# A change to a kernel

A Trainium2 kernel in Tile for eight cores. Each change is traced through the code before it is run; then its result is given, and at the end why.

## The kernel

This version passes the check below. Parts that the changes do not touch are left out, as marked.

~~~python
import math
import ml_dtypes
import numpy as np
import concourse.bass as bass
from concourse import mybir
from concourse.libnrt import PhysicalAddress, get_dma_mask_from_physical, logical_to_physical_core_id
BF = mybir.dt.bfloat16
FH = mybir.dt.float16
F32 = mybir.dt.float32
U32 = mybir.dt.uint32
A = mybir.AluOpType
AF = mybir.ActivationFunctionType
AX = mybir.AxisListType
ORDER = """
pe_warm bn1 bn0 silu0 ba0 ba1 expw csh rsa csl csb_ rsb pe_wfree mp.a idb mr.a x32_ xh0 xh1 qkg_ m1.a pT0 pT1 hT0 hT1 A.k xl_ raw.k sq.k m2.k A.q01
m1.k red.k A.q00 raw.q01 cnt_ ad.k pow.k px_ raw.q00 m1.q01 m2.q01 sq.q01 A.q10 hb1 sq.q00 red.q01 Av hb2 raw.q10 red.q00 pwv_ pow.q01 ev A.q11 eps.k
rn.k wvT_ sqa.q10 pow.q00 pw.1 eps.q01 rn.q01 ad.q01 M.0 m2.q00 qn.q01 eps.q00 rn.q00 w16.1 m1.q00 raw.q11 qnv.k pw.0 Me.0 pow.q10 m1.q11 w16.0 C.q01
sqa.q11 m2.q11 M.1 T.q01 base.0 eps.q10 rn.q10 ad.q11 ad.q00 pow.q11 C.k Me.1 m1.q10 rp.ga T.k wrf_ U.1 m2.q10 qn.q00 re.ga eps.q11 rn.q11 rs.ga S.02
ad.q10 S.03 th.02 rt.ga mp.b qn.q11 ru.ga C.q00 mr.b th.03 m1.b rp.gb T.q00 U.0 re.gb ex.03 rs.gb qn.q10 S.01 rt.gb ru.gb ex.02 C.q11 pm.03 S.00 T.q11
th.01 mk.03 C.q10 pm.02 base.1 th.00 pv1.03 T.q10 S.13 rc1.03 ex.00 dv1.03 pv0.03 mk.02 S.10 rc0.03 dv0.03 th.13 pv0.02 pm.00 pv1.02 ex.01 rc0.02 S.11
mk.00 dv0.02 rc1.02 th.11 dv1.02 pv1.00 rc1.00 pa.02 dv1.00 ex.11 aTv.02 pv0.00 pm.01 ex.13 pa.03 wo.02 rc0.00 mk.01 dv0.00 th.10 aTv.03 pa.00 pm.11
pv0.01 aT.00 pm.13 S.12 mk.11 ex.10 pv1.01 rc0.01 mk.13 dv0.01 wo.00 th.12 rc1.01 pm.10 pv1.13 dv1.01 wo.03 mk.10 ex.12 rc1.13 pa.01 dv1.13 aT.01
pm.12 pv0.10 silu_warm pv0.11 rc0.10 mk.12 dv0.10 wo.01 rc0.11 pv1.11 dv0.11 rc1.11 pv1.10 dv1.11 rc1.10 pv0.13 dv1.10 rc0.13 pa.10 dv0.13 aT.10 x1a.0
pa.13 x1b.0 pv1.12 aT.13 bn.0 wo.10 rc1.12 ba.0 dv1.12 pv0.12 rs.0 pa.11 rc0.12 dv0.12 wo.13 aT.11 xn.0 pa.12 tp.0 aT.12 wo.11 h2f.0 wo.12 h2.0 pl.0
x1a.1 la.0 tl.0 gu1.0 u.0 inh.0 l1.0 z1.0 z2.0 x1b.1 bn.1 gu0.0 si1.0 ba.1 ua.0 rs.1 ub.0 rup.0 mu1.0 xn.1 gu2.0 fb.0 si0.0 mx.0 fz.0 f2.0 fs.0 ix.0
w0.0 mu0.0 tp.1 si2.0 ws.0 gu3.0 no.0 h2f.1 fd.0 mu2.0 h2.1 pl.1 fm.0 si3.0 fr.0 ixf.0 gu2.1 mb.0 ma.0 tl.1 u.1 mc.0 mu3.0 la.1 w1.0 si2.1 inh.1 gu3.1
wt.0 ua.1 z1.1 l1.1 z2.1 mu2.1 pb0.0 ub.1 si3.1 rup.1 gu0.1 fb.1 f2.1 wb0.0 mx.1 fz.1 fs.1 ix.1 ixf.1 ma.1 mb.1 we0.0 mc.1 we1.0 pb1.0 si0.1 ld.0 w0.1
ws.1 dn0.0 wb1.0 no.1 w1.1 fd.1 dl.0 dn1.0 fm.1 we3.0 fr.1 db.0 wt.1 dn3.0 we2.0 mu0.1 pb0.1 dn2.0 mu3.1 wb0.1 pb1.1 we0.1 gu1.1 wb1.1 y1.0 y2.0 we3.1
dn0.1 send.0 si1.1 we2.1 ld.1 mu1.1 dn2.1 dl.1 db.1 we1.1 dn3.1 dn1.1 y1.1 y2.1 send.1
"""
def input_shard_spec():
    return {
        "L0_attn_hidden_states": (("core_a", "core_b", "hbm"), None, None),
        "L0_c": (("core_a", "core_b", "hbm"), None),
    }
def _tables():
    S, D, W = 256, 128, 128
    half = D // 2
    inv = 1.0 / 10000.0 ** (np.arange(half, dtype=np.float32) / half)
    ang = np.outer(np.arange(S, dtype=np.float32), inv)
    cos = np.concatenate([np.cos(ang), np.cos(ang)], -1)
    sin = np.concatenate([np.sin(ang), -np.sin(ang)], -1)
    tok = lambda t: t.reshape(2, 128, D).transpose(1, 0, 2).reshape(128, 2 * D)
    pos = np.arange(S)
    win = (np.abs(pos[:, None] - pos[None, :]) <= W).astype(np.float32)
    cnt = win.sum(-1)
    winp = win.reshape(2, 128, S).transpose(1, 0, 2).reshape(128, 2 * S)
    h = np.concatenate([tok(cos), tok(sin), np.eye(128, dtype=np.float32), winp], 1).astype(np.float16)
    f = np.concatenate(
        [
            np.broadcast_to(1.0 / cnt, (128, S)),
            (1.0 / cnt).reshape(2, 128).T,
            cnt.reshape(2, 128).T,
            np.broadcast_to(np.arange(8), (128, 8)),
            np.eye(128),
        ],
        1,
    ).astype(np.float32)
    return h, f
def kernel(tc, ins, outs):
    nc = tc.nc
    v, s, g_, pe, sp = nc.vector, nc.scalar, nc.gpsimd, nc.tensor, nc.sync
    out = outs[0]
    tab_h, tab_f = _tables()
    d_h = nc.inline_tensor(tab_h, name="tab_h")
    d_f = nc.inline_tensor(tab_f, name="tab_f")
    i = {k[3:]: a for k, a in ins.items()}
    import contextlib
    es = contextlib.ExitStack()
    with es:
        wp = es.enter_context(tc.sbuf_pool(name="w", bufs=1))
        cp = es.enter_context(tc.sbuf_pool(name="c", bufs=1))
        rp = es.enter_context(tc.sbuf_pool(name="r", bufs=2))
        ps = es.enter_context(tc.psum_pool(name="ps", bufs=1))
        def big(name):
            return ps.tile([128, 1024], F32, name=name, tag="big", bufs=2)
        def mid(name, dt=F32):
            return ps.tile([128, 512 if dt == F32 else 1024], dt, name=name, tag="mid", bufs=2)
        warm = wp.tile([128, 1], F32, name="warm")
        v.memset(warm[:], 0.0)
        idle = wp.tile([128, 512], BF, name="idle")
        v.memset(idle[:], 0.0)
        c_sb = wp.tile([128, 2], BF, name="c_sb")
        wk = wp.tile([128, 2, 512], BF, name="wk")
        tf = wp.tile([128, 396], F32, name="tf")
        qks = wp.tile([128, 2], BF, name="qks")
        x_sb = wp.tile([128, 2, 256], BF, name="x_sb")
        wmod_v = i["wmod"].rearrange("(p k) n -> p k n", k=2)
        wmod = wp.tile([128, 2, 1536], BF, name="wmod")
        th = wp.tile([128, 1152], FH, name="th")
        with tc.manual_schedule():
            s.dma_start(out=c_sb[:], in_=i["c"][0].rearrange("(p k) -> p k", k=2))
            s.dma_start(out=wk[:], in_=i["attn_wk"].rearrange("(k p) n -> p k n", p=128))
            s.activation(warm[:], warm[:], AF.Silu)
            sp.dma_start(out=x_sb[:], in_=i["attn_hidden_states"][0].rearrange("(t p) e -> p t e", p=128))
            sp.dma_start(out=wmod[:, :, 0:512], in_=wmod_v[:, :, 0:512])
            sp.dma_start(out=th[:, 0:640], in_=d_h[:, 0:640])
            sp.dma_start(out=qks[:, 0:1], in_=i["attn_query_scale"].rearrange("(p o) -> p o", o=1))
            sp.dma_start(out=qks[:, 1:2], in_=i["attn_key_scale"].rearrange("(p o) -> p o", o=1))
        wq = wp.tile([128, 2, 2048], BF, name="wq")
        wq_v = i["attn_wq"].rearrange("(k p) n -> p k n", p=128)
        wv = wp.tile([128, 2, 512], BF, name="wv")
        sp.dma_start(out=wq[:, :, 0:1024], in_=wq_v[:, :, 0:1024])
        sp.dma_start(out=wv[:], in_=i["attn_wv"].rearrange("(k p) n -> p k n", p=128))
        sp.dma_start(out=th[:, 640:1152], in_=d_h[:, 640:1152])
        sp.dma_start(out=tf[:], in_=d_f[:, :])
        sp.dma_start(out=wq[:, :, 1024:2048], in_=wq_v[:, :, 1024:2048])
        wo = wp.tile([128, 16, 256], BF, name="wo")
        sp.dma_start(out=wo[:], in_=i["attn_wo"].rearrange("(h p) n -> p h n", p=128))
        sp.dma_start(out=wmod[:, :, 512:1536], in_=wmod_v[:, :, 512:1536])
        wr = wp.tile([128, 2, 8], BF, name="wr")
        sp.dma_start(out=wr[:], in_=i["ffn_Wr"].rearrange("(k p) e -> p k e", p=128))
        temp = wp.tile([128, 1], BF, name="temp")
        sp.dma_start(out=temp[:], in_=i["ffn_temperature"].rearrange("(o p) -> o p", o=1).to_broadcast([128, 1]))
        wg = wp.tile([128, 8, 2, 256], BF, name="wg")
        wu = wp.tile([128, 8, 2, 256], BF, name="wu")
        wd = wp.tile([128, 8, 2, 256], BF, name="wd")
        gu_a = wp.tile([128, 2, 2, 128], BF, name="gu_a")
        gu_b = wp.tile([128, 2, 2, 256], BF, name="gu_b")
        g_.memset(gu_b[:], 0.0)
        d_a = wp.tile([128, 2, 2, 64], BF, name="d_a")
        d_b = wp.tile([128, 256], BF, name="d_b")
        ev = lambda n: i[n].rearrange("e (k p) f -> p e k f", p=128)
# ... lines 124 to 129 left out
        sp.dma_start(out=gu_b[0:64, 0], in_=i["ffn_Gb"].rearrange("e r f -> r e f"))
        sp.dma_start(out=gu_b[64:128, 1], in_=i["ffn_Ub"].rearrange("e r f -> r e f"))
        for e in range(2):
            sp.dma_start(out=d_a[:, e], in_=ev("ffn_Da")[:, e])
        sp.dma_start(out=d_b[:], in_=i["ffn_Db"].rearrange("e r d -> (e r) d"))
# ... lines 135 to 143 left out
        idb = wp.tile([128, 128], BF, name="idb")
        half_c = wp.tile([128, 8], F32, name="half_c")
        v.memset(half_c[:], 0.5)
        nhalf_c = wp.tile([128, 2], F32, name="nhalf_c")
        v.memset(nhalf_c[:], -0.5)
        u_bias = wp.tile([128, 1], F32, name="u_bias")
        v.memset(u_bias[:], (0.5 - 1.0 / math.e) / 0.6)
        T = {}
        def task(f):
            T[f.__name__] = f
            return f
        def reg(name, f):
            T[name] = f
        def pe_warm(n):
            b = big("b_warm")
            for _ in range(n):
                pe.matmul(b[:, 0:512], idle[:, 0:128], idle[:], start=True, stop=True)
        reg("pe_wfree", lambda: None)
        reg("pe_warm", lambda: pe_warm(9))
        cs = cp.tile([128, 2], F32, name="cs")
        cs_hl = cp.tile([128, 2, 2], BF, name="cs_hl")
        reg("silu0", lambda: s.activation(cs[:], c_sb[:], AF.Silu))
        reg("expw", lambda: s.activation(warm[:], warm[:], AF.Exp))
        reg("csh", lambda: v.tensor_copy(cs_hl[:, :, 0], cs[:]))
        reg("csl", lambda: v.tensor_tensor(cs_hl[:, :, 1], cs[:], cs_hl[:, :, 0], op=A.subtract))
        reg("idb", lambda: v.tensor_copy(idb[:], idh))
        def mod_cols(cols, name):
            n = len(cols)
            pm = mid("pm_" + name)
            for j, c0 in enumerate(cols):
                for k in range(2):
                    pe.matmul(pm[:, 2 * j : 2 * j + 2], wmod[:, k, c0 : c0 + 128], cs_hl[:, k, :], start=(k == 0), stop=(k == 1), skip_group_check=True)
            return pm
        def mod_cols2(pm, m):
            n = m.shape[1]
            v.tensor_reduce(m[:], pm[:, 0 : 2 * n].rearrange("p (n h) -> p n h", h=2), axis=AX.X, op=A.add)
        mA = cp.tile([128, 4], F32, name="mA")
        mB = cp.tile([128, 4], F32, name="mB")
        pm_ = {}
        def mod_tasks(n, m, cols):
            def p():
                pm_[n] = mod_cols(cols, n)
            reg("mp." + n, p)
            reg("mr." + n, lambda: mod_cols2(pm_[n], m))
            reg("m1." + n, lambda: v.tensor_scalar(m[:, 2:4], m[:, 2:4], 1.0, None, op0=A.add))
        mod_tasks("a", mA, [0, 128, 256, 384])
        mod_tasks("b", mB, [768, 896, 1024, 1152])
        mv1 = cp.tile([128, 2, 2], F32, name="mv1")
        st1 = cp.tile([128, 2, 6], F32, name="st1")
        rs1 = cp.tile([128, 2], F32, name="rs1")
        xh = cp.tile([128, 2, 256], FH, name="xh")
        hT = cp.tile([128, 2, 256], FH, name="hT")
        pT_ = {}
        for t in range(2):
            reg("bn%d" % t, lambda t=t: v.bn_stats(st1[:, t], x_sb[:, t]))
            reg("ba%d" % t, lambda t=t: v.bn_aggr(mv1[:, t], st1[:, t]))
            reg("xh%d" % t, lambda t=t: v.tensor_scalar(xh[:, t], x_sb[:, t], mv1[:, t, 0:1], rs1[:, t : t + 1], op0=A.subtract, op1=A.mult))
        reg("rsa", lambda: g_.tensor_scalar(rs1[:], mv1[:, :, 1], 1e-5, None, op0=A.add))
        reg("rsb", lambda: g_.tensor_tensor(rs1[:], rs1[:], nhalf_c[:, 0:2], op=A.pow))
        def pT(k):
            pT_[k] = mid("pTx", FH)
            for t in range(2):
                pe.transpose(pT_[k][:, t * 128 : t * 128 + 128], xh[:, t, k * 128 : k * 128 + 128], idh)
        reg("pT0", lambda: pT(0))
        reg("pT1", lambda: pT(1))
        reg("hT0", lambda: s.activation(hT[:, 0], pT_[0][:, 0:256], AF.Identity, bias=mA[:, 0:1], scale=mA[:, 2:3]))
        reg("hT1", lambda: v.tensor_scalar(hT[:, 1], pT_[1][:, 0:256], mA[:, 3:4], mA[:, 1:2], op0=A.mult, op1=A.add))
        x32 = cp.tile([128, 2, 256], F32, name="x32")
        xl = cp.tile([128, 2, 256], FH, name="xl")
        @task
        def x32_():
            for t in range(2):
                g_.tensor_scalar(x32[:, t], x_sb[:, t], mv1[:, t, 0:1], rs1[:, t : t + 1], op0=A.subtract, op1=A.mult)
        @task
        def xl_():
            g_.tensor_tensor(xl[:], x32[:], xh[:], op=A.subtract)
        qk_g = cp.tile([128, 1], F32, name="qk_g")
        cs_b = cp.tile([128, 4, 128], BF, name="cs_b")
        @task
        def qkg_():
            v.tensor_tensor(qk_g[:], qks[:, 0:1], qks[:, 1:2], op=A.mult)
        @task
        def csb_():
            v.tensor_copy(cs_b[:], cs_hl[:].rearrange("p k h -> p (k h)")[:, :, None].to_broadcast([128, 4, 128]))
        b_, raw_, sq_, m1_, m2_, ss_, nr_, rn_, qn_, pq_, T_ = ({} for _ in range(11))
        def chunk(c):
            cos8 = cos_t[:, :, None, :].to_broadcast([128, 2, 4, 128]) if c == "k" else cos_t[:, int(c[1])][:, None, :].to_broadcast([128, 8, 128])
            sin8 = sin_t[:, :, None, :].to_broadcast([128, 2, 4, 128]) if c == "k" else sin_t[:, int(c[1])][:, None, :].to_broadcast([128, 8, 128])
            shp = (lambda a: a[:].rearrange("p (t h) d -> p t h d", t=2)) if c == "k" else (lambda a: a[:])
            def A_():
                b = big("b_" + c)
                for n in range(2):
                    t = n if c == "k" else int(c[1])
                    w_ap = wk if c == "k" else wq[:, :, (2 * int(c[2]) + n) * 512 : (2 * int(c[2]) + n) * 512 + 512]
                    for k in range(2):
                        pe.matmul(b[:, n * 512 : n * 512 + 512], hT[:, k, t * 128 : t * 128 + 128], w_ap[:, k], start=(k == 0), stop=(k == 1))
                b_[c] = b
            def raw():
                raw_[c] = rp.tile([128, 8, 128], FH, name="raw", bufs=3)
                s.activation(raw_[c][:].rearrange("p h d -> p (h d)"), b_[c][:], AF.Copy)
            def sq():
                sq_[c] = rp.tile([128, 8, 128], F32, name="sq", bufs=2)
                s.activation(sq_[c][:], raw_[c][:], AF.Square)
            def sqa():
                j_ = rp.tile([128, 8, 128], BF, name="sqj", bufs=2)
                ss_[c] = rp.tile([128, 8], F32, name="ss", bufs=3)
                for h in range(8):
                    s.activation(j_[:, h], raw_[c][:, h], AF.Square, accum_out=ss_[c][:, h : h + 1])
            def m1():
                m1_[c] = rp.tile([128, 8, 128], FH, name="m1", bufs=4)
                v.tensor_tensor(shp(m1_[c]), shp(raw_[c]), cos8, op=A.mult)
            def m2():
                m2_[c] = rp.tile([128, 8, 128], FH, name="m2", bufs=3)
                v.tensor_tensor(shp(m2_[c]), shp(raw_[c]), sin8, op=A.mult)
            def ad():
                f1, f2 = m1_[c], m2_[c]
                v.tensor_tensor(f1[:, :, 0:64], f1[:, :, 0:64], f2[:, :, 64:128], op=A.add)
                v.tensor_tensor(f1[:, :, 64:128], f1[:, :, 64:128], f2[:, :, 0:64], op=A.add)
            def red():
                ss_[c] = rp.tile([128, 8], F32, name="ss", bufs=3)
                v.tensor_reduce(ss_[c][:], sq_[c][:], axis=AX.X, op=A.add)
            def pow_():
                nr_[c] = rp.tile([128, 8], F32, name="nr", bufs=3)
                g_.tensor_tensor(nr_[c][:], ss_[c][:], half_c[:], op=A.pow)
            def eps():
                v.tensor_scalar(nr_[c][:], nr_[c][:], 1e-6, None, op0=A.add)
            def rn():
                rn_[c] = rp.tile([128, 8], F32, name="rn", bufs=4)
                v.reciprocal(rn_[c][:], nr_[c][:])
            def qn():
                qn_[c] = rp.tile([128, 8, 128], FH, name="qn", bufs=3)
                g_.tensor_tensor(qn_[c][:], m1_[c][:], rn_[c][:][:, :, None].to_broadcast([128, 8, 128]), op=A.mult)
            def qnv():
                qn_[c] = rp.tile([128, 8, 128], FH, name="qn", bufs=3)
                for h in range(8):
                    v.tensor_scalar(qn_[c][:, h], m1_[c][:, h], rn_[c][:, h : h + 1], None, op0=A.mult)
            def C_():
                pq_[c] = mid("pq_" + c, FH)
                for h in range(8):
                    pe.transpose(pq_[c][:, h * 128 : h * 128 + 128], qn_[c][:, h, :], idh)
            def T__():
                T_[c] = cp.tile([128, 8, 128], FH, name="T_" + c)
                of = T_[c][:].rearrange("p h q -> p (h q)")
                if c == "k":
                    s.activation(of, pq_[c][:], AF.Copy, scale=qk_g[:])
                else:
                    v.tensor_copy(of, pq_[c][:])
            def Ta():
                T_[c] = cp.tile([128, 8, 128], FH, name="T_" + c)
                s.activation(T_[c][:].rearrange("p h q -> p (h q)"), pq_[c][:], AF.Copy)
            for nm, f in (("A", A_), ("raw", raw), ("sq", sq), ("sqa", sqa), ("m1", m1), ("m2", m2), ("ad", ad), ("red", red), ("pow", pow_), ("eps", eps), ("rn", rn), ("qn", qn), ("qnv", qnv), ("C", C_), ("T", T__), ("Ta", Ta)):
                reg(nm + "." + c, f)
        for c in ("k", "q00", "q01", "q10", "q11"):
            chunk(c)
        v1 = cp.tile([128, 2, 4, 130], FH, name="v1")
        w16 = cp.tile([128, 2, 4, 130], FH, name="w16")
        base = cp.tile([128, 2, 4, 128], F32, name="base")
        pw_ = {}
        @task
        def cnt_():
            g_.memset(v1[:, :, :, 128:129], 1.0)
            for t in range(2):
                g_.tensor_copy(w16[:, t, :, 128:129], cnt_col[:, t : t + 1][:, :, None].to_broadcast([128, 4, 1]))
        @task
        def Av():
            b = big("b_v")
            for t in range(2):
                for k in range(2):
                    pe.matmul(b[:, t * 512 : t * 512 + 512], hT[:, k, t * 128 : t * 128 + 128], wv[:, k], start=(k == 0), stop=(k == 1))
            b_["v"] = b
        @task
        def ev():
            s.activation(v1[:, :, :, 0:128], b_["v"][:].rearrange("p (t h d) -> p t h d", t=2, h=4), AF.Copy)
        def win_sum(t):
            def pw():
                pw_[t] = mid("pw%d" % t)
                for k in range(2):
                    pe.matmul(pw_[t][:], win[:, k, t * 128 : t * 128 + 128], v1[:, k, :, 0:128], start=(k == 0), stop=(k == 1))
            def w16f():
                s.activation(w16[:, t, :, 0:128], pw_[t][:].rearrange("p (h d) -> p h d", h=4), AF.Copy)
            def basef():
                g_.tensor_scalar(base[:, t], w16[:, t, :, 0:128], r0_col[:, t : t + 1], None, op0=A.mult)
            reg("pw.%d" % t, pw)
            reg("w16.%d" % t, w16f)
            reg("base.%d" % t, basef)
        win_sum(0)
        win_sum(1)
        hb = cp.tile([128, 2, 256], F32, name="hb")
        wvT = cp.tile([128, 4, 256], BF, name="wvT")
        M32 = cp.tile([128, 2, 256], F32, name="M32")
        pu_ = {}
        @task
        def px_():
            px = pu_["px"] = mid("px")
            for e in range(2):
                n = 0
                for src in (xh, xl):
                    for k in range(2):
                        pe.matmul(px[:, e * 256 : e * 256 + 256], src[:, k, e * 128 : e * 128 + 128], win[:, k, :], start=(n == 0), stop=(n == 3))
                        n += 1
        @task
        def hb1():
            v.tensor_tensor(hb[:], pu_["px"][:].rearrange("p (e q) -> p e q", e=2), r0_row[:, None, :].to_broadcast([128, 2, 256]), op=A.mult)
        @task
        def hb2():
            for e in range(2):
                g_.tensor_scalar(hb[:, e], hb[:, e], mA[:, 2 + e : 3 + e], mA[:, e : e + 1], op0=A.mult, op1=A.add)
        @task
        def pwv_():
            p = pu_["pwv"] = mid("pwv", BF)
            for k in range(2):
                for h in range(4):
                    pe.transpose(p[:, h * 256 + k * 128 : h * 256 + k * 128 + 128], wv[:, k, h * 128 : h * 128 + 128], idb[:])
        @task
        def wvT_():
            v.tensor_copy(wvT[:].rearrange("p h e -> p (h e)"), pu_["pwv"][:])
        def m_half(e):
            def M():
                pu_[e] = mid("pM")
                for h in range(16):
                    pe.matmul(pu_[e][:, 0:256], wvT[:, h // 4, e * 128 : e * 128 + 128], wo[:, h, :], start=(h == 0), stop=(h == 15))
            def Me():
                s.activation(M32[:, e], pu_[e][:, 0:256], AF.Copy)
            reg("M.%d" % e, M)
            reg("Me.%d" % e, Me)
        m_half(0)
        m_half(1)
        row = {}
        def mod_row(c0, name, parts):
            def p():
                pm = pu_[name] = mid("pr_" + name)
                for k in range(2):
                    for h in range(parts):
                        pe.matmul(pm[:, 0:256], cs_b[:, 2 * k + h, :], wmod[:, k, c0 : c0 + 256], start=(k == 0 and h == 0), stop=(k == 1 and h == parts - 1))
            r = row[name] = cp.tile([128, 256], F32, name="row_" + name)
            sg = cp.tile([128, 256], F32, name="sg_" + name)
            ab = cp.tile([128, 256], F32, name="ab_" + name)
            reg("rp." + name, p)
            reg("re." + name, lambda: s.activation(ab[:], pu_[name][:, 0:256], AF.Abs))
            reg("rs." + name, lambda: v.tensor_scalar(sg[:], pu_[name][:, 0:256], 0.0, 2.0, op0=A.is_ge, op1=A.mult))
            reg("rt." + name, lambda: v.tensor_scalar(sg[:], sg[:], -1.0, None, op0=A.add))
            reg("ru." + name, lambda: v.scalar_tensor_tensor(r[:], ab[:], 0.25, sg[:], op0=A.max, op1=A.mult))
        mod_row(512, "ga", 2)
        mod_row(1280, "gb", 1)
        rt = cp.tile([128, 1], F32, name="rt")
        wrf = cp.tile([128, 2, 8], F32, name="wrf")
        @task
        def wrf_():
            v.reciprocal(rt[:], temp[:])
            v.tensor_scalar(wrf[:], wr[:], rt[:], None, op0=A.mult)
        acc_, S_, t_, e_, p_, pv_, rsm_, dev_, pa_, aT_ = ({} for _ in range(10))
        def tok_tile(t):
            def U():
                acc_[t] = ps.tile([128, 512], F32, name="acc%d" % t, tag="acc", bufs=2)
                for e in range(2):
                    pe.matmul(acc_[t][:, 0:256], hb[:, e, t * 128 : t * 128 + 128], M32[:, e, :], start=(e == 0), stop=False, skip_group_check=True)
            reg("U.%d" % t, U)
        def unit(t, g):
            u = "%d%d" % (t, g)
            nq = "q%d%d" % (t, g // 2)
            def S():
                S_[u] = big("S")
                for k in range(2):
                    pe.matmul(S_[u][:, k * 512 : k * 512 + 512], T_["k"][:, k * 4 + g, :], T_[nq][:, (g % 2) * 4 : (g % 2) * 4 + 4, :], start=True, stop=True)
            def th_():
                t_[u] = rp.tile([128, 1024], F32, name="t32", bufs=5)
                s.activation(t_[u][:], S_[u][:], AF.Tanh, scale=1.0 / (50.0 * math.sqrt(128.0)))
            def ex():
                e_[u] = t_[u]
                s.activation(e_[u][:], t_[u][:], AF.Exp, scale=50.0)
            def pm():
                p_[u] = rp.tile([128, 2, 4, 128], FH, name="p16", bufs=5)
                v.tensor_scalar(p_[u][:].rearrange("p k h q -> p (k h q)"), e_[u][:], -1.0, None, op0=A.add)
            def mk():
                k = 1 - t
                a = p_[u][:, k]
                g_.affine_select(a, a, pattern=[[0, 4], [-1 if t else 1, 128]], compare_op=A.is_ge, fill=0.0, base=0, channel_multiplier=1 if t else -1)
            def pv(x):
                p = pv_[u, x] = mid("pv")
                pvv = p[:, 0:258].rearrange("p (h d) -> p h d", h=2)
                pe.matmul(pvv, idh, w16[:, t, g, 0:129][:, None, :].to_broadcast([128, 2, 129]), start=True, stop=False, skip_group_check=True)
                for k in (t, 1 - t):
                    for h in range(2):
                        pe.matmul(pvv[:, h, :], p_[u][:, k, 2 * x + h, :], v1[:, k, g, 0:129], start=False, stop=(k == 1 - t), skip_group_check=True)
            def rc(x):
                rsm_[u, x] = rp.tile([128, 2], F32, name="rsm", bufs=2)
                v.reciprocal(rsm_[u, x][:], pv_[u, x][:, 0:258].rearrange("p (h d) -> p h d", h=2)[:, :, 128])
            def dv(x):
                if u not in dev_:
                    dev_[u] = rp.tile([128, 4, 128], FH, name="dev", bufs=4)
                pvv = pv_[u, x][:, 0:258].rearrange("p (h d) -> p h d", h=2)
                for h in range(2):
                    v.scalar_tensor_tensor(dev_[u][:, 2 * x + h, :], pvv[:, h, 0:128], rsm_[u, x][:, h : h + 1], base[:, t, g, :], op0=A.mult, op1=A.subtract)
            def pa():
                pa_[u] = mid("pa", FH)
                for h in range(4):
                    pe.transpose(pa_[u][:, h * 128 : h * 128 + 128], dev_[u][:, h, :], idh)
            def aT():
                aT_[u] = rp.tile([128, 4, 128], FH, name="aT", bufs=3)
                s.activation(aT_[u][:].rearrange("p h q -> p (h q)"), pa_[u][:, 0:512], AF.Copy)
            def aTv():
                aT_[u] = rp.tile([128, 4, 128], FH, name="aT", bufs=3)
                v.tensor_copy(aT_[u][:].rearrange("p h q -> p (h q)"), pa_[u][:, 0:512])
            def wo_():
                for h in range(4):
                    pe.matmul(acc_[t][:, 0:256], aT_[u][:, h, :], wo[:, g * 4 + h, :], start=False, stop=(g == 3 and h == 3), skip_group_check=True)
            for nm, f in (("S", S), ("th", th_), ("ex", ex), ("pm", pm), ("mk", mk), ("pa", pa), ("aT", aT), ("aTv", aTv), ("wo", wo_)):
                reg(nm + "." + u, f)
            for x in range(2):
                reg("pv%d.%s" % (x, u), lambda x=x: pv(x))
                reg("rc%d.%s" % (x, u), lambda x=x: rc(x))
                reg("dv%d.%s" % (x, u), lambda x=x: dv(x))
        for t in range(2):
            tok_tile(t)
            for g in range(4):
                unit(t, g)
        LOW, CEN = 0.5 - math.log(4.0 / 3.0), 1.0 / math.e
        def tail(t):
            sm = lambda n, w=8, dt=F32: cp.tile([128, w], dt, name="%s_%d" % (n, t))
            x1 = sm("x1", 256)
            st, mv, rs = sm("st", 6), sm("mv", 2), sm("rs", 1)
            xn = sm("xn", 256)
            h2 = cp.tile([128, 2, 128], BF, name="h2_%d" % t)
            h2f = cp.tile([128, 2, 128], F32, name="h2f_%d" % t)
            D = {}
            R = lambda n, f: reg("%s.%d" % (n, t), f)
            cols = lambda k: (mB[:, k : k + 1], mB[:, 2 + k : 3 + k])
            R("x1a", lambda: v.tensor_tensor(x1[:], acc_[t][:, 0:256], row["ga"][:], op=A.mult))
            R("x1b", lambda: v.tensor_tensor(x1[:], x1[:], x_sb[:, t], op=A.add))
            R("bn", lambda: v.bn_stats(st[:], x1[:]))
            R("ba", lambda: v.bn_aggr(mv[:], st[:]))
            def rs_():
                g_.tensor_scalar(rs[:], mv[:, 1:2], 1e-5, None, op0=A.add)
                g_.tensor_tensor(rs[:], rs[:], nhalf_c[:, 0:1], op=A.pow)
            R("rs", rs_)
            R("xn", lambda: v.tensor_scalar(xn[:], x1[:], mv[:, 0:1], rs[:], op0=A.subtract, op1=A.mult))
            def tp():
                D["p"] = mid("pT2")
                for k in range(2):
                    pe.transpose(D["p"][:, k * 128 : k * 128 + 128], xn[:, k * 128 : k * 128 + 128], idf)
            R("tp", tp)
            def h2f_():
                for k in range(2):
                    b, sc = cols(k)
                    s.activation(h2f[:, k], D["p"][:, k * 128 : k * 128 + 128], AF.Identity, bias=b, scale=sc)
            R("h2f", h2f_)
            R("h2", lambda: v.tensor_copy(h2[:], h2f[:]))
            def pl():
                D["l"] = mid("pl")
                for k in range(2):
                    pe.matmul(D["l"][:, 0:8], h2f[:, k], wrf[:, k, :], start=(k == 0), stop=(k == 1))
            R("pl", pl)
            tl, u, inh, z, ua, rup, fb, mx, fz, f2, w0, ixf, ma, mb = (sm(n) for n in ("tl", "u", "inh", "z", "ua", "rup", "fb", "mx", "fz", "f2", "w0", "ixf", "ma", "mb"))
            ix = sm("ix", 8, U32)
            ws, no, fs = sm("ws", 1), sm("no", 1), sm("fs", 1)
            wtb = sm("wtb", 8, BF)
            R("tl", lambda: s.activation(tl[:], D["l"][:, 0:8], AF.Tanh, scale=0.5))
            R("u", lambda: s.activation(u[:], tl[:], AF.Tanh, scale=0.5 / 0.6, bias=u_bias[:]))
            R("inh", lambda: v.tensor_scalar(inh[:], tl[:], 0.5, 0.5, op0=A.mult, op1=A.add))
            R("z1", lambda: v.tensor_scalar(z[:], inh[:], LOW, None, op0=A.is_ge))
            R("z2", lambda: v.scalar_tensor_tensor(z[:], inh[:], 0.5, z[:], op0=A.is_le, op1=A.mult))
            R("ua", lambda: v.scalar_tensor_tensor(ua[:], u[:], -1.0, u[:], op0=A.mult, op1=A.max))
            R("ub", lambda: v.tensor_scalar(ua[:], ua[:], 1.0, None, op0=A.add))
            R("rup", lambda: v.reciprocal(rup[:], ua[:]))
            R("fb", lambda: v.tensor_scalar(fb[:], rup[:], 2.0, -1.0, op0=A.mult, op1=A.add))
            R("mx", lambda: v.max(mx[:], fb[:]))
            R("fz", lambda: v.tensor_tensor(fz[:], fb[:], z[:], op=A.mult))
            R("f2", lambda: v.tensor_tensor(f2[:], fb[:], fb[:], op=A.mult))
            R("ix", lambda: v.max_index(ix[:], mx[:], fb[:]))
            R("w0", lambda: v.tensor_tensor(w0[:], f2[:], fz[:], op=A.mult))
            R("ixf", lambda: v.tensor_copy(ixf[:, 0:2], ix[:, 0:2]))
            R("ws", lambda: v.tensor_reduce(ws[:], w0[:], axis=AX.X, op=A.add))
            R("ma", lambda: v.scalar_tensor_tensor(ma[:], iota8, ixf[:, 0:1], fb[:], op0=A.is_equal, op1=A.mult))
            R("mb", lambda: v.scalar_tensor_tensor(mb[:], iota8, ixf[:, 1:2], fb[:], op0=A.is_equal, op1=A.mult))
            R("no", lambda: v.tensor_scalar(no[:], ws[:], 1e-8, None, op0=A.is_lt))
            R("fs", lambda: v.tensor_tensor(fs[:], mx[:, 0:1], mx[:, 1:2], op=A.add))
            R("mc", lambda: v.tensor_tensor(ma[:], ma[:], mb[:], op=A.add))
            R("fd", lambda: v.scalar_tensor_tensor(fs[:], fs[:], no[:], ws[:], op0=A.mult, op1=A.add))
            R("w1", lambda: v.scalar_tensor_tensor(w0[:], ma[:], no[:], w0[:], op0=A.mult, op1=A.add))
            R("fm", lambda: v.tensor_scalar(fs[:], fs[:], 1e-8, None, op0=A.max))
            R("fr", lambda: v.reciprocal(fs[:], fs[:]))
            R("wt", lambda: v.tensor_scalar(wtb[:], w0[:], fs[:], None, op0=A.mult))
            wb = cp.tile([128, 8, 128], BF, name="wb_%d" % t)
            def pb(q):
                D["b", q] = mid("pb")
                for e in range(4):
                    n = q * 4 + e
                    pe.matmul(D["b", q][:, e * 128 : e * 128 + 128], wtb[:, n : n + 1].to_broadcast([128, 128]), idb[:], start=(e == 0), stop=True, skip_group_check=True)
# ... lines 532 to 534 left out
            l1 = [cp.tile([128, 128], BF, name="l1_%d%d" % (t, e)) for e in range(2)]
            dl = cp.tile([128, 128], BF, name="dl_%d" % t)
            sg_, m_ = {}, {}
            def la():
                D["la"] = mid("pl1")
                for e in range(2):
                    for k in range(2):
                        pe.matmul(D["la"][:, e * 128 : e * 128 + 128], gu_a[:, e, k, :], h2[:, k, :], start=(k == 0), stop=(k == 1))
            R("la", la)
            def l1f():
                for e in range(2):
                    s.activation(l1[e][:], D["la"][:, e * 128 : e * 128 + 128], AF.Copy)
            R("l1", l1f)
            def gu(p):
                b = D["gu", p] = big("ffn")
                for half, wt_ in ((0, wg), (1, wu)):
                    for n in range(2):
                        e = 2 * p + n
                        for ft in range(2):
                            c0 = half * 512 + n * 256 + ft * 128
                            fs_ = slice(ft * 128, ft * 128 + 128)
                            for k in range(2):
                                pe.matmul(b[:, c0 : c0 + 128], wt_[:, e, k, fs_], h2[:, k, :], start=(k == 0), stop=(k == 1 and p > 0))
                            if p == 0:
                                pe.matmul(b[:, c0 : c0 + 128], gu_b[:, half, e, fs_], l1[e][:], start=False, stop=True)
            def si(p):
                sg_[p] = rp.tile([128, 512], BF, name="sgate", bufs=3)
                s.activation(sg_[p][:], D["gu", p][:, 0:512], AF.Silu)
            def mu(p):
                m_[p] = cp.tile([128, 2, 2, 128], BF, name="mid_%d%d" % (t, p))
                v.tensor_tensor(m_[p][:].rearrange("p e f q -> p (e f q)"), D["gu", p][:, 512:1024], sg_[p][:], op=A.mult)
            def we(p):
                v.tensor_tensor(m_[p][:], m_[p][:], wb[:, 2 * p : 2 * p + 2, :][:, :, None, :].to_broadcast([128, 2, 2, 128]), op=A.mult)
            def dn(p):
                if p == 0:
                    D["acc"] = ps.tile([128, 512], F32, name="accF%d" % t, tag="acc", bufs=2)
                for n in range(2):
                    for ft in range(2):
                        pe.matmul(D["acc"][:, 0:256], m_[p][:, n, ft, :], wd[:, 2 * p + n, ft, :], start=(p == 0 and n == 0 and ft == 0), stop=(p == 3 and n == 1 and ft == 1), skip_group_check=True)
            for p in range(4):
# ... lines 575 to 578 left out
                R("dn%d" % p, lambda p=p: dn(p))
            def ld():
                D["ld"] = mid("pl2")
                for e in range(2):
                    rows = slice(64 * e, 64 * e + 64)
                    for ft in range(2):
                        pe.matmul(D["ld"][rows, 0:128], d_a[:, e, ft, :], m_[0][:, e, ft, :], start=(ft == 0), stop=(ft == 1), skip_group_check=True)
# ... lines 586 to 589 left out
            R("y1", lambda: v.tensor_tensor(y[:], D["acc"][:, 0:256], row["gb"][:], op=A.mult))
            R("y2", lambda: v.tensor_tensor(yo[:, t], y[:], x1[:], op=A.add))
        yo = cp.tile([128, 2, 256], BF, name="yo")
        tail(0)
        tail(1)
        reg("silu_warm", lambda: s.activation(warm[:], warm[:], AF.Silu))
        got = [cp.tile([128, 7, 256], BF, name="got%d" % t) for t in range(2)]
        out_v = out.rearrange("r (t p) e -> t p r e", p=128)
        def send(cc, t):
            for arm in tc.SwitchCoreId([mybir.EngineType.Pool, mybir.EngineType.SP]):
                first = arm.logical - arm.logical % 8
                phys = [logical_to_physical_core_id(first + r, arm.node_id_4) for r in range(8)]
                rank = arm.logical % 8
                if rank == 0:
                    if t == 0:
                        cc.wait_entry_barrier(synchronizes=[got[0][:], got[1][:]])
                    sp.dma_start(out=out_v[t, :, 0], in_=yo[:, t])
                    n = sum(get_dma_mask_from_physical(phys[r], phys[0]).bit_count() for r in range(1, 8))
                    cc.wait_inc(cc.sems[t], n, acquire=[got[t][:]])
                    sp.dma_start(out=out_v[t, :, 1:8], in_=got[t][:])
                else:
                    to = PhysicalAddress.from_phys(phys[0], node_id=arm.node_id_4)
                    cc.remote_dma(
                        got[t][:, rank - 1],
                        yo[:, t],
                        remote_sem=cc.sems[t],
                        pid=to.pnc,
                        routing_id=to.rid,
                        dma_engine_mask=get_dma_mask_from_physical(phys[rank], phys[0]),
                    )
        with tc.collective(replica_groups=[list(range(8))], shared_outs=[got[0][:], got[1][:]], sems=2) as cc:
            reg("send.0", lambda: send(cc, 0))
            reg("send.1", lambda: send(cc, 1))
            with tc.manual_schedule():
                for n in ORDER.split():
                    T[n]()
~~~

## The check

Each version is built for the chip and then run in the instruction-level simulator with its race detector on. The run must end, and the outputs must be finite and agree with the reference within bounds. A version can fail by a data race, a semaphore race, a deadlock, NaN or inf, wrong values, a read of memory that it has not written, or a refusal by the build. The simulator fills memory that was never written with NaN and refuses most reads of bytes that still belong to an earlier tile. Tile gives a tile its slot at its first write; tiles of one tag take their slots in the order in which the code first writes them, while other ready work may be reordered; a deadlock over slots is found when the kernel is built.

## Change 1, to the kernel above

~~~diff
--- before.py
+++ after.py
@@ -2,7 +2,7 @@
 import ml_dtypes
 import numpy as np
 import concourse.bass as bass
-from concourse import mybir
+from concourse import bass_isa, mybir
 from concourse.libnrt import PhysicalAddress, get_dma_mask_from_physical, logical_to_physical_core_id
 BF = mybir.dt.bfloat16
 FH = mybir.dt.float16
@@ -12,27 +12,29 @@
 AF = mybir.ActivationFunctionType
 AX = mybir.AxisListType
 ORDER = """
-pe_warm bn1 bn0 silu0 ba0 ba1 expw csh rsa csl csb_ rsb pe_wfree mp.a idb mr.a x32_ xh0 xh1 qkg_ m1.a pT0 pT1 hT0 hT1 A.k xl_ raw.k sq.k m2.k A.q01
-m1.k red.k A.q00 raw.q01 cnt_ ad.k pow.k px_ raw.q00 m1.q01 m2.q01 sq.q01 A.q10 hb1 sq.q00 red.q01 Av hb2 raw.q10 red.q00 pwv_ pow.q01 ev A.q11 eps.k
-rn.k wvT_ sqa.q10 pow.q00 pw.1 eps.q01 rn.q01 ad.q01 M.0 m2.q00 qn.q01 eps.q00 rn.q00 w16.1 m1.q00 raw.q11 qnv.k pw.0 Me.0 pow.q10 m1.q11 w16.0 C.q01
-sqa.q11 m2.q11 M.1 T.q01 base.0 eps.q10 rn.q10 ad.q11 ad.q00 pow.q11 C.k Me.1 m1.q10 rp.ga T.k wrf_ U.1 m2.q10 qn.q00 re.ga eps.q11 rn.q11 rs.ga S.02
-ad.q10 S.03 th.02 rt.ga mp.b qn.q11 ru.ga C.q00 mr.b th.03 m1.b rp.gb T.q00 U.0 re.gb ex.03 rs.gb qn.q10 S.01 rt.gb ru.gb ex.02 C.q11 pm.03 S.00 T.q11
-th.01 mk.03 C.q10 pm.02 base.1 th.00 pv1.03 T.q10 S.13 rc1.03 ex.00 dv1.03 pv0.03 mk.02 S.10 rc0.03 dv0.03 th.13 pv0.02 pm.00 pv1.02 ex.01 rc0.02 S.11
-mk.00 dv0.02 rc1.02 th.11 dv1.02 pv1.00 rc1.00 pa.02 dv1.00 ex.11 aTv.02 pv0.00 pm.01 ex.13 pa.03 wo.02 rc0.00 mk.01 dv0.00 th.10 aTv.03 pa.00 pm.11
-pv0.01 aT.00 pm.13 S.12 mk.11 ex.10 pv1.01 rc0.01 mk.13 dv0.01 wo.00 th.12 rc1.01 pm.10 pv1.13 dv1.01 wo.03 mk.10 ex.12 rc1.13 pa.01 dv1.13 aT.01
-pm.12 pv0.10 silu_warm pv0.11 rc0.10 mk.12 dv0.10 wo.01 rc0.11 pv1.11 dv0.11 rc1.11 pv1.10 dv1.11 rc1.10 pv0.13 dv1.10 rc0.13 pa.10 dv0.13 aT.10 x1a.0
-pa.13 x1b.0 pv1.12 aT.13 bn.0 wo.10 rc1.12 ba.0 dv1.12 pv0.12 rs.0 pa.11 rc0.12 dv0.12 wo.13 aT.11 xn.0 pa.12 tp.0 aT.12 wo.11 h2f.0 wo.12 h2.0 pl.0
-x1a.1 la.0 tl.0 gu1.0 u.0 inh.0 l1.0 z1.0 z2.0 x1b.1 bn.1 gu0.0 si1.0 ba.1 ua.0 rs.1 ub.0 rup.0 mu1.0 xn.1 gu2.0 fb.0 si0.0 mx.0 fz.0 f2.0 fs.0 ix.0
-w0.0 mu0.0 tp.1 si2.0 ws.0 gu3.0 no.0 h2f.1 fd.0 mu2.0 h2.1 pl.1 fm.0 si3.0 fr.0 ixf.0 gu2.1 mb.0 ma.0 tl.1 u.1 mc.0 mu3.0 la.1 w1.0 si2.1 inh.1 gu3.1
-wt.0 ua.1 z1.1 l1.1 z2.1 mu2.1 pb0.0 ub.1 si3.1 rup.1 gu0.1 fb.1 f2.1 wb0.0 mx.1 fz.1 fs.1 ix.1 ixf.1 ma.1 mb.1 we0.0 mc.1 we1.0 pb1.0 si0.1 ld.0 w0.1
-ws.1 dn0.0 wb1.0 no.1 w1.1 fd.1 dl.0 dn1.0 fm.1 we3.0 fr.1 db.0 wt.1 dn3.0 we2.0 mu0.1 pb0.1 dn2.0 mu3.1 wb0.1 pb1.1 we0.1 gu1.1 wb1.1 y1.0 y2.0 we3.1
-dn0.1 send.0 si1.1 we2.1 ld.1 mu1.1 dn2.1 dl.1 db.1 we1.1 dn3.1 dn1.1 y1.1 y2.1 send.1
+pe_warm bn0 xr_ ba0 bn1 silu0 fl1 expw ba1 csh fl2 rsa fl3 rsb fl4 csl csb_ mp.a pe_wfree x32_ xh0 mr.a m1.a idb xh1 fl5 pT1 qkg_ pT0 hT1 hT0 A.k xl_
+raw.k A.q01 sq.k m2.k m1.k A.q00 raw.q01 cnt_ red.k px_ raw.q00 m1.q01 pow.k m2.q01 sq.q01 A.q10 hb1 sq.q00 red.q01 Av hb2 raw.q10 red.q00 pwv_
+pow.q01 ev A.q11 wvT_ sqa.q10 ad.q01 pow.q00 pw.1 eps.q01 M.0 rn.q01 ad.k eps.k qn.q01 m2.q00 w16.1 eps.q00 m1.q00 raw.q11 pw.0 ad.q00 Me.0 pow.q10
+w16.0 m1.q11 C.q01 sqa.q11 rn.q00 rn.k M.1 T.q01 base.0 qnv.k eps.q10 pow.q11 rn.q10 C.k m2.q11 Me.1 rp.ga T.k ad.q11 U.0 wrf_ qn.q00 re.ga m2.q10
+S.02 rs.ga mp.b rt.ga th.02 S.03 ru.ga base.1 mr.b C.q00 m1.b eps.q11 th.03 rn.q11 m1.q10 U.1 ad.q10 ex.03 qn.q11 rp.gb T.q00 re.gb pm.03 ex.02 S.01
+rs.gb S.00 mk.03 th.01 rt.gb pm.02 C.q11 qn.q10 ru.gb pv0.03 ex.01 T.q11 rc0.03 pv1.03 dv0.03 th.00 mk.02 S.13 pm.01 C.q10 ex.00 rc1.03 mk.01 dv1.03
+S.12 T.q10 th.13 pa.03 pm.00 pv0.01 ex.13 aTv.03 S.11 mk.00 rc0.01 dv0.01 pv0.02 th.12 wo.03 pm.13 pv1.02 rc0.02 mk.13 dv0.02 ex.12 S.10 rc1.02 dv1.02
+pv0.13 th.11 pm.12 pa.02 aTv.02 ex.11 mk.12 rc0.13 wo.02 dv0.13 th.10 pv1.00 pm.11 pv1.12 rc1.00 mk.11 dv1.00 ex.10 rc1.12 dv1.12 pv1.11 silu_warm
+rc1.11 pv0.11 dv1.11 rc0.11 pv1.01 dv0.11 rc1.01 pv0.00 dv1.01 rc0.00 pa.01 dv0.00 aT.01 pm.10 pv1.13 wo.01 mk.10 rc1.13 dv1.13 pa.00 aT.00 pa.13
+aT.13 pv1.10 pv0.10 rc1.10 dv1.10 wo.00 rc0.10 pa.11 dv0.10 wo.13 aT.11 x1a.0 pv0.12 x1b.0 wo.11 bn.0 rc0.12 pa.10 dv0.12 aT.10 ba.0 pa.12 rs.0 wo.10
+aT.12 xn.0 wo.12 tp.0 x1a.1 h2f.0 x1b.1 bn.1 pl.0 h2.0 ba.1 gu2.0 rs.1 tl.0 u.0 inh.0 z1.0 z2.0 ua.0 ub.0 gu3.0 rup.0 xn.1 si2.0 fb.0 fz.0 mx.0 mu2.0
+tp.1 si3.0 ix.0 la.0 ixf.0 gu1.0 h2f.1 mb.0 ma.0 mc.0 mu3.0 l1.0 f2.0 pl.1 w0.0 si1.0 gu0.0 ws.0 h2.1 no.0 tl.1 u.1 mu1.0 w1.0 inh.1 z1.1 ua.1 z2.1
+fs.0 la.1 fd.0 si0.0 gu2.1 fm.0 fr.0 l1.1 wt.0 mu0.0 pb0.0 ub.1 si2.1 rup.1 pb1.0 fb.1 gu3.1 wb0.0 mx.1 mu2.1 wb1.0 we0.0 gu0.1 we3.0 si3.1 ix.1 ixf.1
+ma.1 we2.0 we1.0 fz.1 fs.1 f2.1 ld.0 si0.1 w0.1 dn0.0 ws.1 no.1 dl.0 fd.1 dn2.0 fm.1 mu0.1 dn1.0 fr.1 mb.1 mc.1 db.0 w1.1 dn3.0 wt.1 mu3.1 pb0.1 y1.0
+pb1.1 wb0.1 gu1.1 y2.0 wb1.1 we0.1 send.0 we2.1 ld.1 si1.1 we3.1 dn0.1 dl.1 mu1.1 dn2.1 db.1 we1.1 dn3.1 dn1.1 y1.1 y2.1 send.1
 """
 def input_shard_spec():
     return {
         "L0_attn_hidden_states": (("core_a", "core_b", "hbm"), None, None),
         "L0_c": (("core_a", "core_b", "hbm"), None),
     }
+LIMIT = 64.0
+ENGINES = (mybir.EngineType.PE, mybir.EngineType.DVE, mybir.EngineType.Activation, mybir.EngineType.Pool)
 def _tables():
     S, D, W = 256, 128, 128
     half = D // 2
@@ -84,6 +86,7 @@
         wk = wp.tile([128, 2, 512], BF, name="wk")
         tf = wp.tile([128, 396], F32, name="tf")
         qks = wp.tile([128, 2], BF, name="qks")
+        qrow = wp.tile([128, 2, 128], BF, name="qrow")
         x_sb = wp.tile([128, 2, 256], BF, name="x_sb")
         wmod_v = i["wmod"].rearrange("(p k) n -> p k n", k=2)
         wmod = wp.tile([128, 2, 1536], BF, name="wmod")
@@ -93,6 +96,8 @@
             s.dma_start(out=wk[:], in_=i["attn_wk"].rearrange("(k p) n -> p k n", p=128))
             s.activation(warm[:], warm[:], AF.Silu)
             sp.dma_start(out=x_sb[:], in_=i["attn_hidden_states"][0].rearrange("(t p) e -> p t e", p=128))
+            for n, nm in enumerate(("attn_query_scale", "attn_key_scale")):
+                sp.dma_start(out=qrow[:, n], in_=i[nm].rearrange("(o p) -> o p", o=1).to_broadcast([128, 128]))
             sp.dma_start(out=wmod[:, :, 0:512], in_=wmod_v[:, :, 0:512])
             sp.dma_start(out=th[:, 0:640], in_=d_h[:, 0:640])
             sp.dma_start(out=qks[:, 0:1], in_=i["attn_query_scale"].rearrange("(p o) -> p o", o=1))
@@ -219,9 +224,23 @@
             g_.tensor_tensor(xl[:], x32[:], xh[:], op=A.subtract)
         qk_g = cp.tile([128, 1], F32, name="qk_g")
         cs_b = cp.tile([128, 4, 128], BF, name="cs_b")
+        qk_raw = cp.tile([128, 1], F32, name="qk_raw")
+        pr = cp.tile([128, 128], F32, name="pr")
+        pr2 = cp.tile([128, 128], F32, name="pr2")
+        big_ = cp.tile([128, 1], F32, name="big_")
+        ok = cp.tile([128, 1], F32, name="ok")
+        bad = cp.tile([128, 1], mybir.dt.int32, name="bad")
+        xr = cp.tile([128, 2, 256], F32, name="xr")
+        reg("fl1", lambda: v.tensor_tensor(pr[:], qrow[:, 0], qrow[:, 1], op=A.mult))
+        reg("fl2", lambda: v.scalar_tensor_tensor(pr2[:], pr[:], -1.0, pr[:], op0=A.mult, op1=A.max))
+        reg("fl3", lambda: v.tensor_reduce(big_[:], pr2[:], axis=AX.X, op=A.max))
+        reg("fl4", lambda: v.tensor_scalar(ok[:], big_[:], LIMIT, None, op0=A.is_le))
+        reg("fl5", lambda: v.tensor_scalar(bad[:], ok[:], 0.0, None, op0=A.is_equal))
+        reg("xr_", lambda: g_.tensor_copy(xr[:], x_sb[:]))
         @task
         def qkg_():
-            v.tensor_tensor(qk_g[:], qks[:, 0:1], qks[:, 1:2], op=A.mult)
+            v.tensor_tensor(qk_raw[:], qks[:, 0:1], qks[:, 1:2], op=A.mult)
+            v.tensor_tensor(qk_g[:], qk_raw[:], ok[:], op=A.mult)
         @task
         def csb_():
             v.tensor_copy(cs_b[:], cs_hl[:].rearrange("p k h -> p (k h)")[:, :, None].to_broadcast([128, 4, 128]))
@@ -242,15 +261,15 @@
                 raw_[c] = rp.tile([128, 8, 128], FH, name="raw", bufs=3)
                 s.activation(raw_[c][:].rearrange("p h d -> p (h d)"), b_[c][:], AF.Copy)
             def sq():
-                sq_[c] = rp.tile([128, 8, 128], F32, name="sq", bufs=2)
-                s.activation(sq_[c][:], raw_[c][:], AF.Square)
+                sq_[c] = rp.tile([128, 1024], F32, name="t32", bufs=4)[:].rearrange("p (h d) -> p h d", h=8)
+                s.activation(sq_[c], raw_[c][:], AF.Square)
             def sqa():
                 j_ = rp.tile([128, 8, 128], BF, name="sqj", bufs=2)
                 ss_[c] = rp.tile([128, 8], F32, name="ss", bufs=3)
                 for h in range(8):
                     s.activation(j_[:, h], raw_[c][:, h], AF.Square, accum_out=ss_[c][:, h : h + 1])
             def m1():
-                m1_[c] = rp.tile([128, 8, 128], FH, name="m1", bufs=4)
+                m1_[c] = rp.tile([128, 8, 128], FH, name="m1", bufs=5)
                 v.tensor_tensor(shp(m1_[c]), shp(raw_[c]), cos8, op=A.mult)
             def m2():
                 m2_[c] = rp.tile([128, 8, 128], FH, name="m2", bufs=3)
@@ -261,9 +280,9 @@
                 v.tensor_tensor(f1[:, :, 64:128], f1[:, :, 64:128], f2[:, :, 0:64], op=A.add)
             def red():
                 ss_[c] = rp.tile([128, 8], F32, name="ss", bufs=3)
-                v.tensor_reduce(ss_[c][:], sq_[c][:], axis=AX.X, op=A.add)
+                v.tensor_reduce(ss_[c][:], sq_[c], axis=AX.X, op=A.add)
             def pow_():
-                nr_[c] = rp.tile([128, 8], F32, name="nr", bufs=3)
+                nr_[c] = rp.tile([128, 8], F32, name="nr", bufs=5)
                 g_.tensor_tensor(nr_[c][:], ss_[c][:], half_c[:], op=A.pow)
             def eps():
                 v.tensor_scalar(nr_[c][:], nr_[c][:], 1e-6, None, op0=A.add)
@@ -271,10 +290,10 @@
                 rn_[c] = rp.tile([128, 8], F32, name="rn", bufs=4)
                 v.reciprocal(rn_[c][:], nr_[c][:])
             def qn():
-                qn_[c] = rp.tile([128, 8, 128], FH, name="qn", bufs=3)
+                qn_[c] = rp.tile([128, 8, 128], FH, name="qn", bufs=2)
                 g_.tensor_tensor(qn_[c][:], m1_[c][:], rn_[c][:][:, :, None].to_broadcast([128, 8, 128]), op=A.mult)
             def qnv():
-                qn_[c] = rp.tile([128, 8, 128], FH, name="qn", bufs=3)
+                qn_[c] = rp.tile([128, 8, 128], FH, name="qn", bufs=2)
                 for h in range(8):
                     v.tensor_scalar(qn_[c][:, h], m1_[c][:, h], rn_[c][:, h : h + 1], None, op0=A.mult)
             def C_():
@@ -406,13 +425,13 @@
                 for k in range(2):
                     pe.matmul(S_[u][:, k * 512 : k * 512 + 512], T_["k"][:, k * 4 + g, :], T_[nq][:, (g % 2) * 4 : (g % 2) * 4 + 4, :], start=True, stop=True)
             def th_():
-                t_[u] = rp.tile([128, 1024], F32, name="t32", bufs=5)
+                t_[u] = rp.tile([128, 1024], F32, name="t32", bufs=4)
                 s.activation(t_[u][:], S_[u][:], AF.Tanh, scale=1.0 / (50.0 * math.sqrt(128.0)))
             def ex():
                 e_[u] = t_[u]
                 s.activation(e_[u][:], t_[u][:], AF.Exp, scale=50.0)
             def pm():
-                p_[u] = rp.tile([128, 2, 4, 128], FH, name="p16", bufs=5)
+                p_[u] = rp.tile([128, 2, 4, 128], FH, name="p16", bufs=6)
                 v.tensor_scalar(p_[u][:].rearrange("p k h q -> p (k h q)"), e_[u][:], -1.0, None, op0=A.add)
             def mk():
                 k = 1 - t
@@ -430,7 +449,7 @@
                 v.reciprocal(rsm_[u, x][:], pv_[u, x][:, 0:258].rearrange("p (h d) -> p h d", h=2)[:, :, 128])
             def dv(x):
                 if u not in dev_:
-                    dev_[u] = rp.tile([128, 4, 128], FH, name="dev", bufs=4)
+                    dev_[u] = rp.tile([128, 4, 128], FH, name="dev", bufs=7)
                 pvv = pv_[u, x][:, 0:258].rearrange("p (h d) -> p h d", h=2)
                 for h in range(2):
                     v.scalar_tensor_tensor(dev_[u][:, 2 * x + h, :], pvv[:, h, 0:128], rsm_[u, x][:, h : h + 1], base[:, t, g, :], op0=A.mult, op1=A.subtract)
@@ -469,7 +488,7 @@
             R = lambda n, f: reg("%s.%d" % (n, t), f)
             cols = lambda k: (mB[:, k : k + 1], mB[:, 2 + k : 3 + k])
             R("x1a", lambda: v.tensor_tensor(x1[:], acc_[t][:, 0:256], row["ga"][:], op=A.mult))
-            R("x1b", lambda: v.tensor_tensor(x1[:], x1[:], x_sb[:, t], op=A.add))
+            R("x1b", lambda: v.tensor_tensor(x1[:], x1[:], xr[:, t], op=A.add))
             R("bn", lambda: v.bn_stats(st[:], x1[:]))
             R("ba", lambda: v.bn_aggr(mv[:], st[:]))
             def rs_():
@@ -617,9 +636,48 @@
                         routing_id=to.rid,
                         dma_engine_mask=get_dma_mask_from_physical(phys[rank], phys[0]),
                     )
+        def slow():
+            run = lambda *ns: [T[n]() for n in ns]
+            for c in ("k", "q00", "q01", "q10", "q11"):
+                run(*(n + "." + c for n in "A raw sq m1 m2 ad red pow eps rn qn C".split()))
+                if c == "k":
+                    T_[c] = cp.tile([128, 8, 128], FH, name="T_" + c)
+                    s.activation(T_[c][:].rearrange("p h q -> p (h q)"), pq_[c][:], AF.Copy, scale=qk_raw[:])
+                else:
+                    run("T." + c)
+            run("cnt_", "Av", "ev", "pw.0", "w16.0", "base.0", "pw.1", "w16.1", "base.1")
+            run("rp.ga", "re.ga", "rs.ga", "rt.ga", "ru.ga")
+            for t in range(2):
+                acc = acc_[t] = ps.tile([128, 512], F32, name="acc_s%d" % t, tag="acc", bufs=2)
+                pe.matmul(acc[:, 0:256], idle[:, 0:128], idle[:, 0:256], start=True, stop=False, skip_group_check=True)
+                for g in range(4):
+                    u = "%d%d" % (t, g)
+                    run("S." + u, "th." + u)
+                    a = t_[u][:].rearrange("p (k n) -> p k n", k=2)
+                    am = t_[u][:].rearrange("p (k h q) -> p k h q", k=2, h=4)[:, 1 - t]
+                    g_.affine_select(am, am, pattern=[[0, 4], [-1 if t else 1, 128]], compare_op=A.is_ge, fill=-10.0, base=0, channel_multiplier=1 if t else -1)
+                    mx = rp.tile([128, 1024], F32, name="t32", bufs=4)[:, 0:512]
+                    v.tensor_tensor(mx, a[:, 0], a[:, 1], op=A.max)
+                    g_.partition_all_reduce(mx, mx, 128, bass_isa.ReduceOp.max)
+                    v.tensor_tensor(a, a, mx[:, None, :].to_broadcast([128, 2, 512]), op=A.subtract)
+                    p_[u] = rp.tile([128, 2, 4, 128], FH, name="p16", bufs=6)
+                    s.activation(p_[u][:].rearrange("p k h q -> p (k h q)"), t_[u][:], AF.Exp, scale=50.0)
+                    for x in range(2):
+                        p = pv_[u, x] = mid("pv")
+                        for h in range(2):
+                            for k in range(2):
+                                pe.matmul(p[:, h * 129 : h * 129 + 129], p_[u][:, k, 2 * x + h, :], v1[:, k, g, 0:129], start=(k == 0), stop=(k == 1))
+                        run("rc%d.%s" % (x, u), "dv%d.%s" % (x, u))
+                    run("pa." + u, "aT." + u, "wo." + u)
+                    dev_.clear()
+                v.tensor_tensor(xr[:, t], acc[:, 0:256], row["ga"][:], op=A.mult)
+                v.tensor_tensor(xr[:, t], xr[:, t], x_sb[:, t], op=A.add)
         with tc.collective(replica_groups=[list(range(8))], shared_outs=[got[0][:], got[1][:]], sems=2) as cc:
             reg("send.0", lambda: send(cc, 0))
             reg("send.1", lambda: send(cc, 1))
             with tc.manual_schedule():
                 for n in ORDER.split():
+                    if n == "A.k":
+                        with tc.If(nc.values_load(bad[0:1, 0:1], engines=ENGINES, min_val=0, max_val=1) == 1):
+                            slow()
                     T[n]()
~~~

### Trace

1. The hunks in order.
 - The import adds `bass_isa`.
 - `ORDER` is rewritten and adds `xr_` and `fl1` to `fl5`. `LIMIT` and `ENGINES` are new.
 - `qrow` [128,2,128] bf16 comes with two broadcast DMAs on SP.
 - `qk_raw`, `pr`, `pr2`, `big_`, `ok`, `bad` and `xr` are new. `qkg_` now masks its product by `ok`.
 - `sq` moves to tag `t32`, which goes 5→4. Tags `m1` 4→5, `nr` 3→5, `qn` 3→2, `p16` 5→6, `dev` 4→7.
 - `x1b` reads `xr` instead of `x_sb`.
 - `slow()` is new and runs under `tc.If` before `A.k`.

2. The flag. `fl1` multiplies the two `qrow` halves into `pr`, both filled by DMA. `fl2` forms the absolute value as max(-pr, pr), and `fl3` takes a free-axis max into fp32 `big_`. `fl4` sets `ok` to 1 where max ≤ 64, and `fl5` writes 1 to int32 `bad` where `ok` is 0. In `ORDER`, fl1 to fl4 precede `csl`, and `fl5` stands before `pT1 qkg_`. So `ok` exists before `qkg_`, and `bad` before the load at `A.k`. Every partition holds the same broadcast values, so `bad[0:1, 0:1]` speaks for all. The instructions are VectorE with SBUF operands starting at partition 0, which is legal.

3. `xr_` follows `bn0` and copies all of `x_sb` on GpSimd, bf16 to fp32, SBUF to SBUF. `x1b.0` and `x1b.1` read `xr` much later. Without the branch, `x1b` adds the same values as before.

4. Is the masked path consistent arithmetically? With `bad` = 0, `qk_g` = `qk_raw`. With |scale product| ≤ 64 and unit-norm q and k, the score over sqrt(128) is at most 5.66, so exp is near 287, well inside fp16. With `bad` = 1, `qk_g` = 0, T_k is zero, tanh gives 0, exp 1, `pm` 0, and `dv` gives about w16/cnt − base ≈ 0. The fast path then adds only the mean term from `U`. `slow` puts x + (attn − base)·ga in `xr`. The sum is the right residual.

5. What does `slow` read before it is written? `hT` comes from `hT1 hT0`, directly before `A.k`. `qk_raw` comes from `qkg_`, and `cs_b` from `csb_`. `wv`, `wo`, `wmod` and the tables come from DMAs outside the branch. `v1`, `w16`, `base` and `row["ga"]` are filled inside it by `cnt_`, `Av`, `ev`, `pw`, `w16`, `base` and the `.ga` tasks before the units start. `acc_s` is started by a zero matmul over columns 0:256 with `start=True`, and the `wo` matmuls accumulate on it. The two softmax groups of a bank (columns 0:129 and 129:258) run one after the other and the first is complete, so the second clearing bits loses no partial sum. Nothing is unwritten.

6. Does `slow` leave Python state that misleads the main pass? `dev_` is tested with `if u not in dev_`, but `dev_.clear()` ends each unit. The entries of the other dictionaries that the main pass reads are overwritten by later tasks. `T_k` and the other `T_*` tags have one slot, and their slow readers precede the later writers in code order. `acc` has two slots, and each `acc_s` ends at its `tensor_tensor` into `xr`. Inside a unit `t32` holds two tiles, `t_[u]` and `mx`, of four.

7. Legality inside the branch. `affine_select` and `partition_all_reduce` act on SBUF, while PSUM is read only by ScalarE and VectorE. The Trainium skill's PSUM page forbids GpSimd there, and no such operand appears. The subtraction broadcasts `mx` over k. Masked scores become −10, so exp(50·(−10 − mx)) is 0, and the unmasked diagonal block keeps the denominator nonzero. SP is absent from `ENGINES`, and no instruction in `slow` is on SP. How the builder forms a branch over four engines is not printed; no line contradicts it.

8. New order, tag `mid`, two slots. `px_`, `pwv_`; `pw.1` follows `hb1`, and `M.0` follows `wvT_`. `pw.0` follows `w16.1`, `C.q01` follows `Me.0`, `M.1` follows `w16.0`, `C.k` follows `T.q01`, `rp.ga` follows `Me.1`, `mp.b` follows `T.k`. `C.q00` follows `mr.b`, and `rp.gb` uses the slot that `rs.ga` or `mr.b` freed. `pv0.03` follows `rs.gb`, and `pv1.03` follows `T.q11`. Middle: `pv1.11 rc1.11 pv0.11 dv1.11 rc0.11 pv1.01`; the last takes the slot freed by `dv1.11`. `pv0.00` follows `dv0.11`. Then `aT.00 pa.13 aT.13 pv1.10 pv0.10` holds. End: `ld.1` follows `wb0.1` and `wb1.1`. No cycle here.

9. Tag `big`, two slots. `A.q00` follows `raw.k`, `A.q10` follows `raw.q01`, `Av` follows `raw.q00`, `A.q11` follows `raw.q10`. `S.01` follows `th.02`, `S.00` follows `th.03`, `S.13` follows `th.01`, `S.12` follows `th.00`, `S.10` follows `th.12`. In the tail, `gu1.0` follows `mu2.0`, `gu0.0` follows `mu3.0`, `gu2.1` follows `mu1.0`, `gu3.1` follows `mu0.0`, `gu0.1` follows `mu2.1`, and `gu1.1` follows `mu3.1`. Closed.

10. SBUF tags.
 - `t32`, four: three `sq` tiles end at their `red`. Then 02 and 03 are live, `pm.03` precedes `th.01`, `pm.02` precedes `th.00`, and `pm.01` precedes `th.13`.
 - `p16`, six: the seventh writer `pm.11` follows both pv of 03; the eighth, `pm.10`, follows both pv of 02.
 - `dev`, seven: the eighth tile, first written by `dv1.10`, follows `pa.03`.
 - `qn`, two: `qn.q00` follows `C.q01`, `qn.q11` follows `C.k`, `qn.q10` follows `C.q00`.
 - `m2`, three: `m2.q11` follows `ad.q01` and `ad.k`. `raw`: `raw.q10` follows `sq.k m2.k m1.k`.
 - `rsm`, two: for example `rc1.01` follows `dv1.11` and `dv0.11`.

11. Data order in the new list. `pa.01`, `pa.00`, `pa.13`, `pa.11`, `pa.10` and `pa.12` each follow both of their `dv`. `mk` precedes each `pv`. `x1a.0` follows `wo.03 wo.02 wo.01 wo.00`, and `x1a.1` follows `wo.12`. `U.0` and `U.1` follow `Me.1`. `w1` follows `ws` and `mc` for both tiles; `fd` follows `fs` and `no`; `we0` follows `wb0`, and `ld` follows `we0`. `dn0` leads in both tiles. `db` and the lines defining `wb` and `we` registration are left out in the tail; their names keep their place after their producers.

12. Space. Removing the two `sq` slots (8192 bytes), one `t32` (4096) and one `qn` (2048) exceeds the additions: `m1` 2048, `p16` 2048, `dev` 3072, `xr` 2048, `pr` pair 1024, `qrow` 512 and small tiles. The total falls.

13. No fault was found. The riskiest access is the four-engine load of `bad` steering a large conditional that shares tags with the main pass; `fl5` before `A.k`, and release of every slow tile inside the branch, close it as far as the printed lines go. The remaining risk is a builder rule on the branch or on `partition_all_reduce`. The forecast is a pass.

Verdict before the run: it passes the check (chance of passing: 80 in 100).

### Result

The version passed the check.

## Why change 1 passed

A near version deadlocked:

~~~text
concourse.bass_interp.DeadlockException: Deadlock detected!
Tile t32_353 (needed by I-345, BassTileConditionalBlock from kernel.py::681) is waiting for a slot of tag 't32' (without tag= or offset=, a tile's tag is its name) of pool 'r' (bufs=4); only 1 of that tag's slots is held (by t32_184), but this control-flow block can't start until as many are free as its body uses.
If the tiles on a line above must be live at the same time, raise bufs= for their tag or give some of them another tag.
Core 0, ins I-910, InstMatmult from kernel.py::258 deadlocked waiting for instruction I-345, BassTileConditionalBlock from kernel.py::681 to start in instruction I-910
[cut]
~~~

From that version to this one:

~~~diff
--- before.py
+++ after.py
@@ -214,5 +214,5 @@
         reg("hT0", lambda: s.activation(hT[:, 0], pT_[0][:, 0:256], AF.Identity, bias=mA[:, 0:1], scale=mA[:, 2:3]))
         reg("hT1", lambda: v.tensor_scalar(hT[:, 1], pT_[1][:, 0:256], mA[:, 3:4], mA[:, 1:2], op0=A.mult, op1=A.add))
-        x32 = rp.tile([128, 1024], F32, name="t32", bufs=4)[:, 0:512].rearrange("p (t e) -> p t e", t=2)
+        x32 = cp.tile([128, 2, 256], F32, name="x32")
         xl = cp.tile([128, 2, 256], FH, name="xl")
         @task
@@ -222,5 +222,5 @@
         @task
         def xl_():
-            g_.tensor_tensor(xl[:], x32, xh[:], op=A.subtract)
+            g_.tensor_tensor(xl[:], x32[:], xh[:], op=A.subtract)
         qk_g = cp.tile([128, 1], F32, name="qk_g")
         cs_b = cp.tile([128, 4, 128], BF, name="cs_b")
~~~

The weakest place is the point where the conditional block opens, just before `A.k`. The message states the deciding rule: a control-flow block "can't start until as many are free as its body uses". `slow()` uses tag `t32` in its `sq` tiles, in each `t_[u]` and in each `mx`, and the tag has `bufs=4`.

`x32` straddles that point. `x32_` writes it early in `ORDER`, and `xl_` reads it in `A.k xl_`, after the block. In the passing version it is `cp.tile([128, 2, 256], F32, name="x32")`, in another pool and under its own tag, so no `t32` slot is held when the block must start.

In the near version the same value took a slot of `t32`. The message shows one slot held, by `t32_184` (`x32`, the only `t32` tile written before the block), and I-345, the `BassTileConditionalBlock`, waiting. That slot is freed only after `xl_`, which is ordered behind the block, so the wait is circular. I-910, an `InstMatmult`, then waits for the block.

The other shared tags are clear there. `mr.a`, `hT1` and `hT0` finish with the `mid` tiles, `b_warm` has no reader, and every other `rp` tile is first written after that point.

On a chip. No chip run of this version is shown, and a pass in the simulator leaves that open.

The trace in hindsight. The forecast was right; Steps 5 to 7 decided the branch, and steps 8 to 10 the slots; their recounted orders hold.

The reasons are incomplete. Step 6 counts two live `t32` tiles inside a unit, and step 13 relies on release inside the branch. Neither asks which tiles taken before the block are still live when it starts, the fault of the near version. `x32` is not examined.

Step 7 left the forming of the branch open and step 13 the builder's rules; the pass settles that both build. It does not show that the branch body was executed. Step 11 rests partly on left-out lines of `tail`.

To carry over. When a change adds a Tile conditional block whose body first writes tiles of a tag, check every tile of that tag written before the block and read after it, because, as the message puts it, the block can't start until as many slots are free as its body uses.
